# GroupNorm and attention block with a pipelined five-engine schedule: ordering the transposed-probability copies against the value products

A Trainium2 kernel in raw Bass, reviewed for correctness before it was run.

## The reference

~~~python
import numpy as np
import jax
import jax.numpy as jnp
def _softmax(x, axis=-1):
    return jax.nn.softmax(x, axis=axis)
def _gelu(x):
    return jax.nn.gelu(x, approximate=True)
def _silu(x):
    return jax.nn.silu(x)
def _sigmoid(x):
    return jax.nn.sigmoid(x)
def _layernorm(x, axis=-1, eps=1e-5):
    m = jnp.mean(x, axis=axis, keepdims=True)
    v = jnp.var(x, axis=axis, keepdims=True)
    return (x - m) / jnp.sqrt(v + eps)
def _scatter_add(tgt, idx, src, axis=0):
    return tgt.at[idx].add(src)
def _segment_sum(src, seg, n):
    return jax.ops.segment_sum(src, seg, n)
kernel_name = 'mk_conv_seq_d1_conv_nchw256_124839'
def setup_inputs(seed: int = 0):
    np.random.seed(seed)
    _w = jnp.asarray
    def _rec_inputs():
        import jax
        import jax.numpy as jnp
        _gk = jax.random.key(seed)
        x = 7.22e-05 + 1 * jax.random.normal(jax.random.fold_in(_gk, 1), (32, 256, 32, 32), jnp.float32)
        return x
    x = _rec_inputs()
    def _L0_conv_setup():
        import jax, jax.numpy as jnp
        import numpy as np
        EPS = 1e-05
        GROUPS = 8
        def group_norm(x, w, b):
            B, C, H, W = x.shape
            xg = x.reshape(B, GROUPS, C // GROUPS, H, W)
            mu = xg.mean(axis=(2, 3, 4), keepdims=True)
            var = xg.var(axis=(2, 3, 4), keepdims=True)
            xn = ((xg - mu) * jax.lax.rsqrt(var + EPS)).reshape(B, C, H, W)
            return xn * w[None, :, None, None] + b[None, :, None, None]
        key = jax.random.key(seed)
        ks = jax.random.split(key, 6)
        B, C, H, W = (32, 256, 32, 32)
        x = jax.random.normal(ks[0], (B, C, H, W), dtype=jnp.float32)
        norm_w = jnp.ones((C,), dtype=jnp.float32)
        norm_b = jnp.zeros((C,), dtype=jnp.float32)
        qkv_w = jax.random.normal(ks[1], (3 * C, C), dtype=jnp.float32) * C ** (-0.5)
        proj_w = jax.random.normal(ks[2], (C, C), dtype=jnp.float32) * C ** (-0.5)
        proj_b = jnp.zeros((C,), dtype=jnp.float32)
        return {'x': x, 'norm_w': norm_w, 'norm_b': norm_b, 'qkv_w': qkv_w, 'proj_w': proj_w, 'proj_b': proj_b}
    _L0_conv_all = _L0_conv_setup()
    _L0_conv_in = {k: v for k, v in _L0_conv_all.items() if k in ('norm_w', 'norm_b', 'qkv_w', 'proj_w', 'proj_b', )}
    del _L0_conv_all
    return {
        "x": x,
        "L0_conv_norm_w": _L0_conv_in["norm_w"],
        "L0_conv_norm_b": _L0_conv_in["norm_b"],
        "L0_conv_qkv_w": _L0_conv_in["qkv_w"],
        "L0_conv_proj_w": _L0_conv_in["proj_w"],
        "L0_conv_proj_b": _L0_conv_in["proj_b"],
    }
def reference(x, L0_conv_norm_w, L0_conv_norm_b, L0_conv_qkv_w, L0_conv_proj_w, L0_conv_proj_b):
    import jax
    import jax.numpy as jnp
    def _L0_conv_ref(x, norm_w, norm_b, qkv_w, proj_w, proj_b):
        import jax, jax.numpy as jnp
        import numpy as np
        EPS = 1e-05
        GROUPS = 8
        def group_norm(x, w, b):
            B, C, H, W = x.shape
            xg = x.reshape(B, GROUPS, C // GROUPS, H, W)
            mu = xg.mean(axis=(2, 3, 4), keepdims=True)
            var = xg.var(axis=(2, 3, 4), keepdims=True)
            xn = ((xg - mu) * jax.lax.rsqrt(var + EPS)).reshape(B, C, H, W)
            return xn * w[None, :, None, None] + b[None, :, None, None]
        B, C, H, W = x.shape
        N = H * W
        h = group_norm(x, norm_w, norm_b)
        qkv = jnp.einsum('oc,bchw->bohw', qkv_w, h)
        q, k, v = jnp.split(qkv, 3, axis=1)
        q = q.reshape(B, C, N).transpose(0, 2, 1)
        k = k.reshape(B, C, N)
        v = v.reshape(B, C, N).transpose(0, 2, 1)
        attn = jnp.einsum('bnc,bcm->bnm', q, k) * C ** (-0.5)
        attn = jax.nn.softmax(attn, axis=-1)
        out = jnp.einsum('bnm,bmc->bnc', attn, v)
        out = out.transpose(0, 2, 1).reshape(B, C, H, W)
        proj = jnp.einsum('oc,bchw->bohw', proj_w, out) + proj_b[None, :, None, None]
        return x + proj
    def _gn(v, G=32, eps=1e-5):
        B_, C_, H_, W_ = v.shape
        g = v.reshape(B_, G, C_ // G, H_, W_)
        m = jnp.mean(g, axis=(2, 3, 4), keepdims=True)
        s = jnp.var(g, axis=(2, 3, 4), keepdims=True)
        return ((g - m) / jnp.sqrt(s + eps)).reshape(v.shape)
    def _ln_c(v, eps=1e-6):
        m = jnp.mean(v, axis=1, keepdims=True)
        s = jnp.var(v, axis=1, keepdims=True)
        return (v - m) / jnp.sqrt(s + eps)
    def _ln_t(v, eps=1e-5):
        m = jnp.mean(v, axis=-1, keepdims=True)
        s = jnp.var(v, axis=-1, keepdims=True)
        return (v - m) / jnp.sqrt(s + eps)
    def _to_tokens(v):
        B_, C_, H_, W_ = v.shape
        return v.reshape(B_, C_, H_ * W_).transpose(0, 2, 1)
    def _from_tokens(t, like):
        B_, C_, H_, W_ = like.shape
        return t.transpose(0, 2, 1).reshape(B_, C_, H_, W_)
    x = _L0_conv_ref(x, L0_conv_norm_w, L0_conv_norm_b, L0_conv_qkv_w, L0_conv_proj_w, L0_conv_proj_b)
    return x
_drawn_inputs = setup_inputs
def setup_inputs(seed=0):
    import zlib
    import numpy as np
    out = dict(_drawn_inputs(seed))
    spreads = {'L0_conv_norm_w': (1.0, 0.2), 'L0_conv_norm_b': (0.0, 0.1), 'L0_conv_proj_b': (0.0, 0.1)}
    factors = {}
    for name, (base, spread) in spreads.items():
        noise = np.random.default_rng([zlib.crc32(name.encode()), seed]).standard_normal(out[name].shape)
        drawn = base * np.exp(spread * noise) if base else spread * noise
        out[name] = jnp.asarray(drawn.astype(out[name].dtype))
    for name, factor in factors.items():
        out[name] = (out[name] * factor).astype(out[name].dtype)
    return out
~~~

## The kernel before

This version failed with a data race:

~~~text
RaceCondition: Single-core race (core 0)
WRITE(pT_hi) without proper synchronization with prior op READ(pT_hi) which is PE instruction #300, but this WRITE is only synchronized with PE instructions through #294.
Prior Instruction I-2383 :  PE Matmult out=[dt.float32@ps_out_set+512:[[1024, 128], [1, 512]]] in=[dt.float32r@pT_hi_set+3072:[[8192, 128], [1, 512]], dt.float32r@val_lo_set+1664:[[2048, 128], [1, 128]]] start_tensor_calc=False stop_tensor_calc=False tile_size=(128, 128) tile_position=(0, 0) 
Current Instruction I-804 : ACT TensorCopy wait:S[pair_moved_0]>=512 out=[dt.float32r@pT_hi_set:[[8192, 128], [512, 8], [1, 128]]] in=[dt.float32@moved_set:[[4096, 128], [32, 8], [256, 4], [1, 32]]]  update:S[pT_hi_ready]++1
~~~

~~~python
from contextlib import ExitStack
import concourse.bass as bass
from concourse import mybir
ALU = mybir.AluOpType
ACT = mybir.ActivationFunctionType
AX_X = mybir.AxisListType.X
F32 = mybir.dt.float32
F32R = mybir.dt.float32r
P = 128
GROUPS = 8
EPS = 1e-5
DMA_INC = 16
BANK = 512
STEPS = 8
def positive(count):
    return not isinstance(count, int) or count > 0
def within(value, end):
    return not isinstance(value, int) or 0 <= value < end
def attention_block(nc, x, norm_w, norm_b, qkv_w, proj_w, proj_b, out):
    B, C, N = x.shape
    CT = C // P
    KB = N // P
    Q = 32
    QUARTERS = P // Q
    HALVES = N // BANK
    QB = BANK // P
    SCALE = float(C) ** -0.5
    GROUP = C // GROUPS
    OT = 3 * C // P
    LAST = B * STEPS
    assert KB == STEPS and HALVES == 2 and CT == 2 and P % GROUP == 0 and B % 2 == 0
    x_v = x.rearrange("b (t p) n -> b p t n", p=P)
    x_half = x.rearrange("b (t p) (h n) -> b h p t n", p=P, h=HALVES)
    out_half = out.rearrange("b (t p) (h n) -> b h p t n", p=P, h=HALVES)
    with ExitStack() as ctx:
        def sb(name, shape, dt=F32):
            return ctx.enter_context(nc.sbuf_tensor(name, shape, dt))
        def ps(name, shape):
            return ctx.enter_context(nc.psum_tensor(name, shape, F32))
        def sem(name):
            return ctx.enter_context(nc.semaphore(name))
        flipped = sb("flipped", [P, 2, 2, N])
        moved = sb("moved", [P, 2, 2, QUARTERS, N // QUARTERS])
        qkv_rows = flipped[:].rearrange("p a b n -> p (a b n)")[:, 0:OT * C].rearrange("p (t c) -> p t c", c=C)
        first_rows = moved[:].rearrange("p a b s n -> p (a b s n)")[:, 0:2 * CT * C].rearrange("p (t c) -> p t c", c=C)
        proj_rows = first_rows[:, 0:CT]
        projT = first_rows[:, CT:2 * CT]
        mixw_hi = sb("mixw_hi", [P, CT, C], F32R)
        mixw_lo = sb("mixw_lo", [P, CT, C], F32R)
        valw_hi = sb("valw_hi", [P, CT, C], F32R)
        valw_lo = sb("valw_lo", [P, CT, C], F32R)
        gain_w = sb("gain_w", [P, CT])
        gain_b = sb("gain_b", [P, CT])
        out_b = sb("out_b", [P, CT])
        ident = sb("ident", [P, P])
        group_mean = sb("group_mean", [P, P])
        minus_half = sb("minus_half", [P, CT])
        x_sb = sb("x_sb", [P, 2, CT, N])
        bn = sb("bn", [P, CT, HALVES, 6])
        chan = sb("chan", [P, CT, 2])
        mu = sb("mu", [P, 2, CT])
        dev = sb("dev", [P, CT])
        dev2 = sb("dev2", [P, CT])
        spread = sb("spread", [P, CT])
        var_eps = sb("var_eps", [P, CT])
        rstd = sb("rstd", [P, CT])
        gain = sb("gain", [P, CT])
        h_hi = sb("h_hi", [P, 2, CT, N], F32R)
        h_lo = sb("h_lo", [P, 2, CT, N], F32R)
        mix_hi = sb("mix_hi", [P, CT, N], F32R)
        mix_lo = sb("mix_lo", [P, CT, N], F32R)
        val_hi = sb("val_hi", [P, KB, C], F32R)
        val_lo = sb("val_lo", [P, KB, C], F32R)
        neg_max = sb("neg_max", [P, 2])
        row_sum = sb("row_sum", [P, 2])
        row_inv = sb("row_inv", [P, 2])
        probs = sb("probs", [P, 2, N])
        pT_hi = sb("pT_hi", [P, HALVES, KB, BANK], F32R)
        pT_lo = sb("pT_lo", [P, HALVES, KB, BANK], F32R)
        y = sb("y", [P, HALVES, CT, BANK])
        ps_scores = ps("ps_scores", [P, 2, N])
        ps_fold = ps_scores[:, 1].rearrange("p (w t c) -> p w t c", w=2, t=CT)
        ps_task = ps("ps_task", [P, 2, BANK])
        ps_out = ps("ps_out", [P, CT, BANK])
        qkv_loaded = sem("qkv_loaded")
        proj_loaded = sem("proj_loaded")
        vectors_loaded = sem("vectors_loaded")
        x_loaded = [sem("x_loaded_even"), sem("x_loaded_odd")]
        again_loaded = [sem("again_loaded_0"), sem("again_loaded_1")]
        stored = [sem("stored_0"), sem("stored_1")]
        zeroed = sem("zeroed")
        ident_ready = sem("ident_ready")
        half_ready = sem("half_ready")
        mean_zeroed = sem("mean_zeroed")
        const_ready = sem("const_ready")
        projT_done = sem("projT_done")
        projT_ready = sem("projT_ready")
        mixw_done = sem("mixw_done")
        valw_done = sem("valw_done")
        fold_hi = sem("fold_hi")
        fold_lo = sem("fold_lo")
        bn_ready = sem("bn_ready")
        chan_ready = sem("chan_ready")
        mean_done = sem("mean_done")
        dev_ready = sem("dev_ready")
        dev2_ready = sem("dev2_ready")
        spread_ready = sem("spread_ready")
        var_done = sem("var_done")
        var_ready = sem("var_ready")
        rstd_ready = sem("rstd_ready")
        gain_ready = sem("gain_ready")
        centred = sem("centred")
        h_hi_ready = sem("h_hi_ready")
        h_ready = sem("h_ready")
        task_done = sem("task_done")
        task_hi = sem("task_hi")
        task_lo = sem("task_lo")
        scores_done = sem("scores_done")
        max_ready = sem("max_ready")
        exp_done = sem("exp_done")
        inv_ready = sem("inv_ready")
        scaled = sem("scaled")
        flip_ready = sem("flip_ready")
        pair_moved = [sem(f"pair_moved_{k}") for k in range(STEPS // 2)]
        pT_hi_ready = sem("pT_hi_ready")
        pT_lo_ready = sem("pT_lo_ready")
        pv_done = sem("pv_done")
        y_ready = sem("y_ready")
        TASKS = [(0, "last", 3), (1, "mix", (0, 1)), (2, "mix", (1, 1)), (5, "values", 0), (5, "next", (0, 0)),
                 (6, "values", 1), (6, "next", (1, 0)), (7, "values", 2)]
        def tasks_of(b, i):
            exists = {"last": positive(b) and within(b - 1, B), "mix": within(b, B), "values": within(b, B),
                      "next": within(b + 1, B)}
            return [(k, kind, arg) for k, (at, kind, arg) in enumerate(TASKS) if at == i and exists[kind]]
        def task_count(g, i, k):
            return (g - i) + k + 2
        def task_target(kind, arg, mix, val):
            if kind in ("mix", "next"):
                tile, half = arg
                return mix[:, tile, half * BANK:(half + 1) * BANK]
            return val[:, 2 * arg:2 * arg + 2]
        def turned(pT, i):
            blk = i % STEPS
            return pT[:, blk // QB, :, (blk % QB) * P:(blk % QB + 1) * P].rearrange("p j (s r) -> p j s r", r=Q)
        def arrived(i):
            blk = i % STEPS
            return moved[:, blk // 2 % 2, blk % 2].rearrange("p s (j r) -> p j s r", r=Q)
        def held(eng, count):
            if not isinstance(count, int):
                eng.compute_val(count)
            return count
        def over_steps(eng, step):
            def image(b, odd, g, pair):
                for i in range(STEPS):
                    step(b, i, g + i, odd, pair)
            for b in range(2):
                image(b, b, b * STEPS, 0)
            with eng.Fori(1, B // 2 - 1) as pair:
                first = eng.snap(pair * (2 * STEPS))
                for odd in range(2):
                    image(pair * 2 + odd, odd, first + odd * STEPS, pair)
            for b in range(B - 2, B):
                image(b, b % 2, b * STEPS, b // 2)
            for i in range(STEPS + 1):
                step(B + i // STEPS, i % STEPS, B * STEPS + i, i // STEPS, (B + i // STEPS) // 2)
        block = ctx.enter_context(nc.Block())
        @block.sync
        def _(sp):
            def load_x(b, odd):
                sp.dma_start(x_sb[:, odd], x_v[b]).then_inc(x_loaded[odd], DMA_INC)
            load_x(0, 0)
            sp.dma_start(qkv_rows[:], qkv_w.rearrange("(t p) c -> p t c", p=P)).then_inc(qkv_loaded, DMA_INC)
            sp.dma_start(proj_rows[:], proj_w.rearrange("(t p) c -> p t c", p=P)).then_inc(proj_loaded, DMA_INC)
            for tile, vector in ((gain_w, norm_w), (gain_b, norm_b), (out_b, proj_b)):
                sp.dma_start(tile[:], vector.rearrange("(t p) -> p t", p=P),
                             allow_slow_non_contiguous=True).then_inc(vectors_loaded, DMA_INC)
            load_x(1, 1)
            def load_again(b, half):
                if positive(b):
                    sp.wait_ge(stored[half], DMA_INC * b)
                sp.dma_start(y[:, half], x_half[b, half]).then_inc(again_loaded[half], DMA_INC)
            def store(b, half):
                held(sp, b * (C * N) * 4)
                sp.wait_ge(y_ready, CT * (HALVES * b + half + 1))
                sp.dma_start(out_half[b, half], y[:, half]).then_inc(stored[half], DMA_INC)
            def step(b, i, g, odd, pair):
                if i == 0 and within(b + 2, B):
                    sp.wait_ge(h_ready, CT * (b + 1))
                    load_x(b + 2, odd)
                if i % 2 == 1 and within(g, LAST):
                    flips, splits = held(sp, g + 1), held(sp, g - 3)
                    sp.wait_ge(flip_ready, flips)
                    if positive(splits):
                        sp.wait_ge(pT_lo_ready, splits)
                    at = i // 2 % 2
                    for s in range(QUARTERS):
                        for d in range(QUARTERS):
                            sp.dma_start(moved[d * Q:(d + 1) * Q, at, :, s],
                                         flipped[s * Q:(s + 1) * Q, at, :, d * (N // QUARTERS):(d + 1) * (N // QUARTERS)]
                                         ).then_inc(pair_moved[i // 2], DMA_INC)
                if i == 2 and positive(b - 1):
                    store(b - 2, 1)
                if i == 2 and positive(b) and within(b - 1, B):
                    load_again(b - 1, 1)
                if i == 6 and positive(b):
                    store(b - 1, 0)
                if i == 6 and within(b, B):
                    load_again(b, 0)
            over_steps(sp, step)
            store(B - 1, 1)
            for half in range(HALVES):
                sp.wait_ge(stored[half], DMA_INC * B)
        @block.gpsimd
        def _(pool):
            nc.gpsimd.memset(ident[:], 0.0).then_inc(zeroed, 1)
            pool.wait_ge(zeroed, 1)
            nc.gpsimd.affine_select(out=ident[:], in_=ident[:], compare_op=ALU.not_equal, fill=1.0, base=0,
                                    pattern=[[-1, P]], channel_multiplier=1).then_inc(ident_ready, 1)
            def deviation(c):
                pool.wait_ge(var_ready, c + 1)
                if positive(c):
                    pool.wait_ge(gain_ready, c)
                nc.gpsimd.tensor_tensor(rstd[:], var_eps[:], minus_half[:], ALU.pow).then_inc(rstd_ready, 1)
            pool.wait_ge(half_ready, 1)
            deviation(0)
            def step(b, i, g, odd, pair):
                if i == 1 and within(b + 1, B):
                    deviation(b + 1)
            over_steps(pool, step)
        @block.scalar
        def _(act):
            act.wait_ge(projT_done, 1)
            nc.scalar.copy(projT, ps_scores[:, 0, 0:CT * C]).then_inc(projT_ready, 1)
            act.wait_ge(mixw_done, 1)
            nc.scalar.mul(mixw_hi[:], ps_fold[:, 0], SCALE).then_inc(fold_hi, 1)
            act.wait_ge(valw_done, 1)
            nc.scalar.copy(valw_hi[:], ps_fold[:, 1]).then_inc(fold_hi, 1)
            def task_high(g, i, k, kind, arg):
                act.wait_ge(task_done, task_count(g, i, k))
                nc.scalar.copy(task_target(kind, arg, mix_hi, val_hi), ps_task[:, k % 2]).then_inc(task_hi, 1)
            def norm_high(c, odd):
                act.wait_ge(vectors_loaded, 3 * DMA_INC)
                for t in range(CT):
                    act.wait_ge(centred, CT * c + t + 1)
                    nc.scalar.activation(h_hi[:, odd, t], x_sb[:, odd, t], ACT.Identity,
                                         bias=gain_b[:, t:t + 1]).then_inc(h_hi_ready, 1)
            norm_high(0, 0)
            for tile in range(CT):
                task_high(0, 0, tile - 1, "next", (tile, 0))
            def step(b, i, g, odd, pair):
                s = i % 2
                if within(g - 4, LAST):
                    pairs = (g - 4 - (i - 4) % STEPS) * (QUARTERS * QUARTERS * DMA_INC // STEPS)
                    act.wait_ge(pair_moved[(i - 4) % STEPS // 2], pairs + QUARTERS * QUARTERS * DMA_INC)
                    nc.scalar.copy(turned(pT_hi, i - 4), arrived(i - 4)).then_inc(pT_hi_ready, 1)
                if within(g, LAST):
                    act.wait_ge(max_ready, g + 1)
                    nc.scalar.activation(probs[:, s], ps_scores[:, s], ACT.Exp, bias=neg_max[:, s:s + 1],
                                         accum_out=row_sum[:, s:s + 1]).then_inc(exp_done, 1)
                    act.wait_ge(inv_ready, g + 1)
                    nc.scalar.mul(probs[:, s], probs[:, s], row_inv[:, s:s + 1]).then_inc(scaled, 1)
                for k, kind, arg in tasks_of(b, i):
                    task_high(g, i, k, kind, arg)
                if i == 2 and within(b + 1, B):
                    norm_high(b + 1, 1 - odd)
            over_steps(act, step)
        @block.vector
        def _(dve):
            nc.vector.memset(minus_half[:], -0.5).then_inc(half_ready, 1)
            nc.vector.memset(group_mean[:], 0.0).then_inc(mean_zeroed, 1)
            dve.wait_ge(mean_zeroed, 1)
            for k in range(P // GROUP):
                members = slice(k * GROUP, (k + 1) * GROUP)
                nc.vector.memset(group_mean[members, members], 1.0 / GROUP).then_inc(const_ready, 1)
            def channel_stats(c, odd, pair, t):
                if t == 0:
                    dve.wait_ge(x_loaded[odd], DMA_INC * (pair + 1))
                for k in range(HALVES):
                    nc.vector.bn_stats(bn[:, t, k], x_sb[:, odd, t, k * BANK:(k + 1) * BANK]).then_inc(bn_ready, 1)
                before = held(dve, c)
                all_stats = held(dve, HALVES * (CT * c + t + 1))
                dve.wait_ge(x_loaded[0], DMA_INC)
                if t == 0 and positive(c):
                    dve.wait_ge(spread_ready, before)
                dve.wait_ge(bn_ready, all_stats)
                nc.vector.bn_aggr(chan[:, t], bn[:, t]).then_inc(chan_ready, 1)
            def group_stats(c, odd, ps_mean):
                dve.wait_ge(mean_done, c + 1)
                nc.vector.tensor_tensor(dev[:], chan[:, :, 0], ps_mean, ALU.subtract).then_inc(dev_ready, 1)
                nc.vector.tensor_copy(mu[:, odd], ps_mean).then_inc(dev_ready, 1)
                dve.wait_ge(dev_ready, 2 * (c + 1))
                nc.vector.tensor_tensor(dev2[:], dev[:], dev[:], ALU.mult).then_inc(dev2_ready, 1)
                dve.wait_ge(dev2_ready, c + 1)
                nc.vector.tensor_tensor(spread[:], dev2[:], chan[:, :, 1], ALU.add).then_inc(spread_ready, 1)
            def group_var(c, ps_var):
                dve.wait_ge(var_done, c + 1)
                if positive(c):
                    dve.wait_ge(rstd_ready, c)
                nc.vector.tensor_scalar(var_eps[:], ps_var, EPS, None, ALU.add).then_inc(var_ready, 1)
            def centre(c, odd):
                dve.wait_ge(vectors_loaded, 3 * DMA_INC)
                dve.wait_ge(rstd_ready, c + 1)
                nc.vector.tensor_tensor(gain[:], rstd[:], gain_w[:], ALU.mult).then_inc(gain_ready, 1)
                dve.wait_ge(gain_ready, c + 1)
                for t in range(CT):
                    nc.vector.tensor_scalar(x_sb[:, odd, t], x_sb[:, odd, t], mu[:, odd, t:t + 1],
                                            gain[:, t:t + 1], ALU.subtract, ALU.mult).then_inc(centred, 1)
            def norm_low(c, odd, t):
                dve.wait_ge(h_hi_ready, CT * c + t + 1)
                nc.vector.scalar_tensor_tensor(h_lo[:, odd, t], x_sb[:, odd, t], gain_b[:, t:t + 1],
                                               h_hi[:, odd, t].bitcast(F32), ALU.add,
                                               ALU.subtract).then_inc(h_ready, 1)
            def task_low(g, i, k, kind, arg):
                dve.wait_ge(task_hi, task_count(g, i, k))
                nc.vector.tensor_tensor(task_target(kind, arg, mix_lo, val_lo), ps_task[:, k % 2],
                                        task_target(kind, arg, mix_hi, val_hi).bitcast(F32),
                                        ALU.subtract).then_inc(task_lo, 1)
            for t in range(CT):
                channel_stats(0, 0, 0, t)
            group_stats(0, 0, ps_out[:, 0, 0:CT])
            group_var(0, ps_out[:, 1, 0:CT])
            dve.wait_ge(fold_hi, 1)
            nc.vector.scalar_tensor_tensor(mixw_lo[:], ps_fold[:, 0], SCALE, mixw_hi[:].bitcast(F32),
                                           ALU.mult, ALU.subtract).then_inc(fold_lo, 1)
            dve.wait_ge(fold_hi, 2)
            nc.vector.tensor_tensor(valw_lo[:], ps_fold[:, 1], valw_hi[:].bitcast(F32),
                                    ALU.subtract).then_inc(fold_lo, 1)
            centre(0, 0)
            for t in range(CT):
                norm_low(0, 0, t)
            for t in range(CT):
                channel_stats(1, 1, 0, t)
            for tile in range(CT):
                task_low(0, 0, tile - 1, "next", (tile, 0))
            def residual(b, half):
                dve.wait_ge(pv_done, HALVES * b + half + 1)
                dve.wait_ge(again_loaded[half], DMA_INC * (b + 1))
                for t in range(CT):
                    nc.vector.scalar_tensor_tensor(y[:, half, t], ps_out[:, t], out_b[:, t:t + 1], y[:, half, t],
                                                   ALU.add, ALU.add).then_inc(y_ready, 1)
            def step(b, i, g, odd, pair):
                s = i % 2
                if i == 0 and positive(b - 1):
                    residual(b - 2, 1)
                if i == 4 and positive(b) and within(b - 1, B):
                    residual(b - 1, 0)
                if within(g, LAST):
                    dve.wait_ge(scores_done, g + 1)
                    nc.vector.tensor_reduce(neg_max[:, s:s + 1], ps_scores[:, s], AX_X, ALU.max,
                                            negate=True).then_inc(max_ready, 1)
                if within(g - 4, LAST):
                    dve.wait_ge(pT_hi_ready, g - 3)
                    nc.vector.tensor_tensor(turned(pT_lo, i - 4), arrived(i - 4), turned(pT_hi, i - 4).bitcast(F32),
                                            ALU.subtract).then_inc(pT_lo_ready, 1)
                if within(g, LAST):
                    dve.wait_ge(exp_done, g + 1)
                    nc.vector.reciprocal(row_inv[:, s:s + 1], row_sum[:, s:s + 1]).then_inc(inv_ready, 1)
                if i == 2 and within(b + 1, B):
                    centre(b + 1, 1 - odd)
                if i == 3 and within(b + 1, B):
                    for t in range(CT):
                        norm_low(b + 1, 1 - odd, t)
                if i in (5, 7) and within(b + 2, B):
                    channel_stats(b + 2, odd, pair + 1, (i - 5) // 2)
                if within(g, LAST):
                    dve.wait_ge(scaled, g + 1)
                    nc.vector.transpose(flipped[:, i // 2 % 2, s], probs[:, s]).then_inc(flip_ready, 1)
                for k, kind, arg in tasks_of(b, i):
                    task_low(g, i, k, kind, arg)
                if i == 0 and within(b + 1, B):
                    group_stats(b + 1, 1 - odd, ps_task[:, 1, 0:CT])
                if i == 1 and within(b + 1, B):
                    group_var(b + 1, ps_task[:, 0, 0:CT])
            over_steps(dve, step)
        @block.tensor
        def _(pe):
            def split_product(dst, weights, moving, start, stop):
                (w_hi, w_lo), (m_hi, m_lo) = weights, moving
                nc.tensor.matmul(dst, w_hi, m_hi, start=start, stop=False)
                nc.tensor.matmul(dst, w_hi, m_lo, start=False, stop=False)
                return nc.tensor.matmul(dst, w_lo, m_hi, start=False, stop=stop)
            pe.wait_ge(ident_ready, 1)
            pe.wait_ge(proj_loaded, DMA_INC)
            for k in range(CT):
                for t in range(CT):
                    at = k * C + t * P
                    last = nc.tensor.transpose(ps_scores[:, 0, at:at + P], proj_rows[:, t, k * P:(k + 1) * P], ident[:])
            last.then_inc(projT_done, 1)
            pe.wait_ge(qkv_loaded, DMA_INC)
            for c in range(CT):
                for t in range(CT):
                    last = nc.tensor.matmul(ps_fold[:, 0, c], qkv_rows[:, t, c * P:(c + 1) * P],
                                            qkv_rows[:, CT + t], start=(t == 0), stop=(t == CT - 1))
            last.then_inc(mixw_done, 1)
            pe.wait_ge(projT_ready, 1)
            for c in range(CT):
                for t in range(CT):
                    last = nc.tensor.matmul(ps_fold[:, 1, c], qkv_rows[:, 2 * CT + t, c * P:(c + 1) * P],
                                            projT[:, t], start=(t == 0), stop=(t == CT - 1))
            last.then_inc(valw_done, 1)
            def mean_over_groups(c, dst):
                pe.wait_ge(chan_ready, CT * (c + 1))
                nc.tensor.matmul(dst, group_mean[:], chan[:, :, 0], start=True, stop=True).then_inc(mean_done, 1)
            def var_over_groups(c, dst):
                pe.wait_ge(spread_ready, c + 1)
                nc.tensor.matmul(dst, group_mean[:], spread[:], start=True, stop=True).then_inc(var_done, 1)
            def task(k, kind, arg, odd):
                bank = ps_task[:, k % 2]
                if kind in ("mix", "next"):
                    tile, half = arg
                    chans = slice(tile * P, (tile + 1) * P)
                    cols = slice(half * BANK, (half + 1) * BANK)
                    for k in range(CT):
                        last = split_product(bank, (mixw_hi[:, k, chans], mixw_lo[:, k, chans]),
                                             (h_hi[:, odd, k, cols], h_lo[:, odd, k, cols]), k == 0, k == CT - 1)
                else:
                    for m in range(2):
                        keys = slice((2 * arg + m) * P, (2 * arg + m + 1) * P)
                        for k in range(CT):
                            last = split_product(bank[:, m * C:(m + 1) * C],
                                                 (h_hi[:, odd, k, keys], h_lo[:, odd, k, keys]),
                                                 (valw_hi[:, k], valw_lo[:, k]), k == 0, k == CT - 1)
                last.then_inc(task_done, 1)
            def keys_by_quarter(h, odd, k, half):
                return h[:, odd, k].rearrange("p (j d a) -> p d j a", d=QUARTERS, a=Q)[:, 2 * half:2 * half + 2]
            pe.wait_ge(const_ready, P // GROUP)
            mean_over_groups(0, ps_out[:, 0, 0:CT])
            var_over_groups(0, ps_out[:, 1, 0:CT])
            pe.wait_ge(fold_lo, 2)
            pe.wait_ge(h_ready, CT)
            for tile in range(CT):
                task(tile - 1, "next", (tile, 0), 0)
            def products(b, i, g):
                half, quarter = i // QB, i % QB
                if quarter == 0:
                    pe.wait_ge(pT_lo_ready, g - 4)
                    if positive(HALVES * (b - 1) + half):
                        pe.wait_ge(y_ready, CT * (HALVES * (b - 1) + half))
                if half == 0:
                    k = [k for k, (_, kind, arg) in enumerate(TASKS) if kind in ("values", "last") and arg == quarter][0]
                    pe.wait_ge(task_lo, task_count(g, i, k) - (0 if k == 0 else STEPS))
                for m in range(2 * quarter, 2 * quarter + 2):
                    for t in range(CT):
                        chans = slice(t * P, (t + 1) * P)
                        last = split_product(ps_out[:, t], (val_hi[:, m, chans], val_lo[:, m, chans]),
                                             (pT_hi[:, half, m], pT_lo[:, half, m]), m == 0, m == KB - 1)
                if quarter == QB - 1:
                    last.then_inc(pv_done, 1)
            def step(b, i, g, odd, pair):
                s = i % 2
                if within(g, LAST):
                    if i == 0:
                        pe.wait_ge(task_lo, g if positive(g) else CT)
                    if i == 4:
                        pe.wait_ge(task_lo, task_count(g, i, 2))
                    if positive(g - 1):
                        pe.wait_ge(exp_done, g - 1)
                    q = slice(i * P, (i + 1) * P)
                    for half in range(HALVES):
                        for k in range(CT):
                            last = split_product(ps_scores[:, s, half * BANK:(half + 1) * BANK],
                                                 (mix_hi[:, k, q], mix_lo[:, k, q]),
                                                 (keys_by_quarter(h_hi, odd, k, half),
                                                  keys_by_quarter(h_lo, odd, k, half)), k == 0, k == CT - 1)
                    last.then_inc(scores_done, 1)
                for k, kind, arg in tasks_of(b, i):
                    pe.wait_ge(task_lo, task_count(g, i, k) - 2)
                    if k == 1 and within(b + 1, B):
                        pe.wait_ge(dev_ready, 2 * (b + 2))
                    if k == 2 and within(b + 1, B):
                        pe.wait_ge(var_ready, b + 2)
                    if kind == "next":
                        pe.wait_ge(h_ready, CT * (b + 2))
                    task(k, kind, arg, odd if kind in ("mix", "values") else 1 - odd)
                if i == 0 and within(b + 1, B):
                    pe.wait_ge(task_lo, task_count(g, i, -1))
                    mean_over_groups(b + 1, ps_task[:, 1, 0:CT])
                if i == 1 and within(b + 1, B):
                    pe.wait_ge(task_lo, task_count(g, i, 0))
                    var_over_groups(b + 1, ps_task[:, 0, 0:CT])
                if within(g - STEPS, LAST):
                    products(b, i, g)
            over_steps(pe, step)
_INS = ["x", "L0_conv_norm_w", "L0_conv_norm_b", "L0_conv_qkv_w", "L0_conv_proj_w", "L0_conv_proj_b"]
def kernel(**inputs):
    import numpy as _np
    import concourse.bacc as _bacc
    from concourse import mybir as _mybir
    from concourse.bass_utils import run_bass_kernel_spmd as _run
    nc = _bacc.Bacc("TRN2", target_bir_lowering=False, num_devices=1)
    arrays, args = {}, []
    shape = inputs["x"].shape
    for name in _INS:
        a = _np.ascontiguousarray(inputs[name])
        if name == "x":
            a = a.reshape(shape[0], shape[1], shape[2] * shape[3])
        arrays[f"in_{name}_dram"] = a
        args.append(nc.dram_tensor(f"in_{name}_dram", a.shape, _mybir.dt.from_np(a.dtype), kind="ExternalInput").ap())
    flat = (shape[0], shape[1], shape[2] * shape[3])
    args.append(nc.dram_tensor("out_dram", flat, _mybir.dt.float32, kind="ExternalOutput").ap())
    attention_block(nc, *args)
    r = _run(nc, [arrays], core_ids=[0])
    return r.results[0]["out_dram"].reshape(shape)
~~~

## The change

The kernel runs group norm, folded QKV and projection weights, softmax attention and the residual for 32 images, using hi/lo float32r splits on the PE. It pipelines eight query blocks per image across the engines with hand-placed semaphores. The change makes ScalarE wait on `pv_done` before it starts refilling a half of `pT_hi`, so that the value products of the previous image have finished reading that half. One wait per half suffices, because the later three copies into the half follow it in ScalarE's program order.

~~~diff
--- before.py
+++ after.py
@@ -250,8 +250,10 @@
             def step(b, i, g, odd, pair):
                 s = i % 2
                 if within(g - 4, LAST):
                     pairs = (g - 4 - (i - 4) % STEPS) * (QUARTERS * QUARTERS * DMA_INC // STEPS)
+                    if i % QB == 0 and positive(HALVES * b + i // QB - 2):
+                        act.wait_ge(pv_done, HALVES * b + i // QB - 2)
                     act.wait_ge(pair_moved[(i - 4) % STEPS // 2], pairs + QUARTERS * QUARTERS * DMA_INC)
                     nc.scalar.copy(turned(pT_hi, i - 4), arrived(i - 4)).then_inc(pT_hi_ready, 1)
                 if within(g, LAST):
                     act.wait_ge(max_ready, g + 1)
~~~

## The check

The check is the build for the chip, then a run in the instruction-level simulator with its race detector on. The run must end, and the outputs must be finite and agree with the reference within bounds. The ways it can end:

A. it passes
B. a data race: two accesses to the same memory (SBUF, PSUM or DRAM) that nothing orders, a PSUM bank conflict among them
C. a semaphore race: a wait that different increments can meet, or an increment or clear that is not ordered with a wait and can change what the wait sees
D. deadlock or hang: instructions wait on each other for ever, whether the build finds the cycle, the simulator stops, or the run times out
E. NaN or inf turns up in an output or on the way
F. wrong values: finite, but they differ from the reference by more than the check allows
G. a read of memory that was never written or still holds another tile's data, or an access out of bounds
H. the build refuses the kernel: no space, an operand or instruction that the hardware rules do not allow, or a check of the builder such as low-precision accumulation
I. the chip stops the program with an error

## The review, before the run

**The changed wait.** ScalarE at step (b, i) copies block g-4. Steps i=0..3 fill half 1 with image b-1, and i=4..7 fill half 0 with image b.
- PE raises `pv_done` at the end of steps (b, 3) and (b, 7), reaching 2b-1 and 2b.
- Refilling half 1 at (b, 0) needs the products of (b-1, 7), which is 2b-2. Refilling half 0 at (b, 4) needs those of (b, 3), which is 2b-1.
- `HALVES * b + i // QB - 2` gives exactly 2b-2 and 2b-1. `positive` skips the first fill of each half. The tail (32, 0) asks for 62, which PE reaches at (31, 7).
- The reported race was step g=12 against PE #300. `pv_done`=1 falls on #306, so it is covered.
- `pT_lo` follows through `dve.wait_ge(pT_hi_ready, g - 3)`.
- The wait adds no cycle. Products (b, 0..3) need only `pT_lo` of image b-1, `residual(b-2, 1)` and earlier `task_lo` counts.

**Other reuse, checked safe.**
- `flipped`: overwritten after `pT_hi_ready` g-3, which implies that pair's DMAs landed.
- `moved`: SP waits `pT_lo_ready` g-3 before refilling.
- `val`: each values task follows, on PE, the products that last read its key blocks.
- `h`: ScalarE rewrites a slot at (b, 2), after it has waited for the "last" task of (b, 0).
- `ps_out`: waits `y_ready`. `y`: `stored`, `again_loaded` and `y_ready` alternate with one transfer in flight.
- `ps_scores`: waits `exp_done` g-1. The mean and var results in `ps_task` are held by `dev_ready` and `var_ready`.
- `x_sb` reload waits `h_ready`; the `x_loaded` counts match `pair`.
- PSUM takes 4+2+2 = 8 banks, and SBUF is about 170 KiB per partition.
- Key order through `keys_by_quarter`, the 32x32 transpose and the 16 DMAs returns key j*128+d*32+a to partition d*32+a. The weight folds and softmax are algebraically right.

**Task counters, which deserve the least trust.** `task_count` returns `(g - i) + k + 2`, where k is the index in `TASKS`. That assumes every earlier entry of the image ran.
- Startup runs two tasks. Image 0 omits "last" (k=0), and the startup pair makes up for it: k=1 gives 3.
- Images 1 to 30 run eight each, so 2 + 7 + 240 = 249 before image 31.
- In image 31, `"next": within(b + 1, B)` is `within(32, 32)`, which is False. Entries k=4 and k=6 are dropped, but `enumerate` keeps the original k for the rest.
- k=0, 1, 2, 3 bring `task_done` to 250, 251, 252, 253, matching the waits.
- At (31, 6), k=5 runs. PE waits `task_lo` ≥ 255-2 = 253, which is met, and raises `task_done` to 254.
- ScalarE runs `act.wait_ge(task_done, task_count(g, i, k))` = 248+5+2 = 255. It has 254 and stops. `task_hi` and `task_lo` stay at 253.
- PE can pass the scores of (31, 7), since `exp_done` ≥ 254 is met by the exp of (31, 5) and earlier. It then reaches k=7 and waits `task_lo` ≥ 257-2 = 255, which needs ScalarE to move.
- The only increment that could give 255 is that k=7 task. ScalarE waits for PE, and PE waits through VectorE for ScalarE.

Nothing else increments `task_done`: `last.then_inc(task_done, 1)` fires once per executed task. Image 31 is traced with plain integers, so the filter really drops the two entries. The earlier version stopped at g=12 and never reached g=254.

**Build.** The new dynamic wait has the same form as those on VectorE and PE, so a refusal is unlikely.

Chances: A 3%, B 5%, C 1%, D 86%, E 1%, F 1%, G 1%, H 2%, I 0%.

Forecast: D

## The result

The version deadlocked.

~~~text
DeadlockException: Deadlock detected!
simulate(): machine quiescent with 52 timeline(s) still parked — deadlock:
  core 0 I-1189: parked on SemWait { wait: SyncWait { sync_type: semaphore, id: 133, ant_name: Some("task_done"), wait_mode: sem_ge_imm, wait_value: Some(255), wait_reg: None }, receive_overhead_ns: 8 }
  core 0 I-1191: parked on DeviceAcquire { device: Engine { engine: Activation, component: WAIT_STAGE }, role: OTHER, parts: DeviceParts { mask: 65535, mode: 0 } }
  core 0 I-1193: parked on DeviceAcquire { device: Engine { engine: Activation, component: WAIT_STAGE }, role: OTHER, parts: DeviceParts { mask: 65535, mode: 0 } }
  core 0 I-1195: parked on DeviceAcquire { device: Engine { engine: Activation, component: WAIT_STAGE }, role: OTHER, parts: DeviceParts { mask: 65535, mode: 0 } }
  core 0 I-1197: parked on DeviceAcquire { device: Engine { engine: Activation, component: WAIT_STAGE }, role: OTHER, parts: DeviceParts { mask: 65535, mode: 0 } }
  core 0 I-1199: parked on DeviceAcquire { device: Engine { engine: Activation, component: WAIT_STAGE }, role: OTHER, parts: DeviceParts { mask: 65535, mode: 0 } }
  core 0 I-2018: parked on SemWait { wait: SyncWait { sync_type: semaphore, id: 134, ant_name: Some("task_hi"), wait_mode: sem_ge_imm, wait_value: Some(255), wait_reg: None }, receive_overhead_ns: 7 }
  core 0 I-2020: parked on DeviceAcquire { device: Engine { engine: DVE, component: WAIT_STAGE }, role: OTHER, parts: DeviceParts { mask: 65535, mode: 0 } }
  core 0 I-2022: parked on DeviceAcquire { device: Engine { engine: DVE, component: WAIT_STAGE }, role: OTHER, parts: DeviceParts { mask: 65535, mode: 0 } }
  core 0 I-2024: parked on DeviceAcquire { device: Engine { engine: DVE, component: WAIT_STAGE }, role: OTHER, parts: DeviceParts { mask: 65535, mode: 0 } }
  core 0 I-2026: parked on DeviceAcquire { device: Engine { engine: DVE, component: WAIT_STAGE }, role: OTHER, parts: DeviceParts { mask: 65535, mode: 0 } }
  core 0 I-2028: parked on DeviceAcquire { device: Engine { engine: DVE, component: WAIT_STAGE }, role: OTHER, parts: DeviceParts { mask: 65535, mode: 0 } }
  core 0 I-2030: parked on DeviceAcquire { device: Engine { engine: DVE, component: WAIT_STAGE }, role: OTHER, parts: DeviceParts { mask: 65535, mode: 0 } }
  core 0 I-3793: parked on DeviceAcquire { device: Engine { engine: PE, component: WAIT_STAGE }, role: OTHER, parts: DeviceParts { mask: 65535, mode: 0 } }
[cut]
~~~

## The repair

A later version passed the same check. Against the failing version:

~~~diff
--- before.py
+++ after.py
@@ -132,8 +132,15 @@
             exists = {"last": positive(b) and within(b - 1, B), "mix": within(b, B), "values": within(b, B),
                       "next": within(b + 1, B)}
             return [(k, kind, arg) for k, (at, kind, arg) in enumerate(TASKS) if at == i and exists[kind]]
-        def task_count(g, i, k):
-            return (g - i) + k + 2
+        def left_out(b, k):
+            following = [n for n, (_, kind, _) in enumerate(TASKS) if kind == "next"]
+            if not isinstance(b, int) or b < B - 1:
+                return 0
+            return len([n for n in following if b == B or n < k])
+        def task_count(b, first, k):
+            return first + k + 2 - left_out(b, k)
+        def bank_of(b, k):
+            return (k - left_out(b, k)) % 2
         def task_target(kind, arg, mix, val):
             if kind in ("mix", "next"):
                 tile, half = arg
@@ -235,9 +242,9 @@
             nc.scalar.mul(mixw_hi[:], ps_fold[:, 0], SCALE).then_inc(fold_hi, 1)
             act.wait_ge(valw_done, 1)
             nc.scalar.copy(valw_hi[:], ps_fold[:, 1]).then_inc(fold_hi, 1)
-            def task_high(g, i, k, kind, arg):
-                act.wait_ge(task_done, task_count(g, i, k))
-                nc.scalar.copy(task_target(kind, arg, mix_hi, val_hi), ps_task[:, k % 2]).then_inc(task_hi, 1)
+            def task_high(b, first, k, kind, arg):
+                act.wait_ge(task_done, task_count(b, first, k))
+                nc.scalar.copy(task_target(kind, arg, mix_hi, val_hi), ps_task[:, bank_of(b, k)]).then_inc(task_hi, 1)
             def norm_high(c, odd):
                 act.wait_ge(vectors_loaded, 3 * DMA_INC)
                 for t in range(CT):
@@ -262,7 +269,7 @@
                     act.wait_ge(inv_ready, g + 1)
                     nc.scalar.mul(probs[:, s], probs[:, s], row_inv[:, s:s + 1]).then_inc(scaled, 1)
                 for k, kind, arg in tasks_of(b, i):
-                    task_high(g, i, k, kind, arg)
+                    task_high(b, g - i, k, kind, arg)
                 if i == 2 and within(b + 1, B):
                     norm_high(b + 1, 1 - odd)
             over_steps(act, step)
@@ -312,9 +319,9 @@
                 nc.vector.scalar_tensor_tensor(h_lo[:, odd, t], x_sb[:, odd, t], gain_b[:, t:t + 1],
                                                h_hi[:, odd, t].bitcast(F32), ALU.add,
                                                ALU.subtract).then_inc(h_ready, 1)
-            def task_low(g, i, k, kind, arg):
-                dve.wait_ge(task_hi, task_count(g, i, k))
-                nc.vector.tensor_tensor(task_target(kind, arg, mix_lo, val_lo), ps_task[:, k % 2],
+            def task_low(b, first, k, kind, arg):
+                dve.wait_ge(task_hi, task_count(b, first, k))
+                nc.vector.tensor_tensor(task_target(kind, arg, mix_lo, val_lo), ps_task[:, bank_of(b, k)],
                                         task_target(kind, arg, mix_hi, val_hi).bitcast(F32),
                                         ALU.subtract).then_inc(task_lo, 1)
             for t in range(CT):
@@ -368,7 +375,7 @@
                     dve.wait_ge(scaled, g + 1)
                     nc.vector.transpose(flipped[:, i // 2 % 2, s], probs[:, s]).then_inc(flip_ready, 1)
                 for k, kind, arg in tasks_of(b, i):
-                    task_low(g, i, k, kind, arg)
+                    task_low(b, g - i, k, kind, arg)
                 if i == 0 and within(b + 1, B):
                     group_stats(b + 1, 1 - odd, ps_task[:, 1, 0:CT])
                 if i == 1 and within(b + 1, B):
@@ -406,8 +413,8 @@
             def var_over_groups(c, dst):
                 pe.wait_ge(spread_ready, c + 1)
                 nc.tensor.matmul(dst, group_mean[:], spread[:], start=True, stop=True).then_inc(var_done, 1)
-            def task(k, kind, arg, odd):
-                bank = ps_task[:, k % 2]
+            def task(turn, kind, arg, odd):
+                bank = ps_task[:, turn]
                 if kind in ("mix", "next"):
                     tile, half = arg
                     chans = slice(tile * P, (tile + 1) * P)
@@ -431,7 +438,7 @@
             pe.wait_ge(fold_lo, 2)
             pe.wait_ge(h_ready, CT)
             for tile in range(CT):
-                task(tile - 1, "next", (tile, 0), 0)
+                task((tile - 1) % 2, "next", (tile, 0), 0)
             def products(b, i, g):
                 half, quarter = i // QB, i % QB
                 if quarter == 0:
@@ -440,7 +447,7 @@
                         pe.wait_ge(y_ready, CT * (HALVES * (b - 1) + half))
                 if half == 0:
                     k = [k for k, (_, kind, arg) in enumerate(TASKS) if kind in ("values", "last") and arg == quarter][0]
-                    pe.wait_ge(task_lo, task_count(g, i, k) - (0 if k == 0 else STEPS))
+                    pe.wait_ge(task_lo, task_count(b, g - i, 0) if k == 0 else task_count(b - 1, g - i - STEPS, k))
                 for m in range(2 * quarter, 2 * quarter + 2):
                     for t in range(CT):
                         chans = slice(t * P, (t + 1) * P)
@@ -454,7 +461,7 @@
                     if i == 0:
                         pe.wait_ge(task_lo, g if positive(g) else CT)
                     if i == 4:
-                        pe.wait_ge(task_lo, task_count(g, i, 2))
+                        pe.wait_ge(task_lo, task_count(b, g - i, 2))
                     if positive(g - 1):
                         pe.wait_ge(exp_done, g - 1)
                     q = slice(i * P, (i + 1) * P)
@@ -466,19 +473,19 @@
                                                   keys_by_quarter(h_lo, odd, k, half)), k == 0, k == CT - 1)
                     last.then_inc(scores_done, 1)
                 for k, kind, arg in tasks_of(b, i):
-                    pe.wait_ge(task_lo, task_count(g, i, k) - 2)
+                    pe.wait_ge(task_lo, task_count(b, g - i, k) - 2)
                     if k == 1 and within(b + 1, B):
                         pe.wait_ge(dev_ready, 2 * (b + 2))
                     if k == 2 and within(b + 1, B):
                         pe.wait_ge(var_ready, b + 2)
                     if kind == "next":
                         pe.wait_ge(h_ready, CT * (b + 2))
-                    task(k, kind, arg, odd if kind in ("mix", "values") else 1 - odd)
+                    task(bank_of(b, k), kind, arg, odd if kind in ("mix", "values") else 1 - odd)
                 if i == 0 and within(b + 1, B):
-                    pe.wait_ge(task_lo, task_count(g, i, -1))
+                    pe.wait_ge(task_lo, task_count(b, g - i, -1))
                     mean_over_groups(b + 1, ps_task[:, 1, 0:CT])
                 if i == 1 and within(b + 1, B):
-                    pe.wait_ge(task_lo, task_count(g, i, 0))
+                    pe.wait_ge(task_lo, task_count(b, g - i, 0))
                     var_over_groups(b + 1, ps_task[:, 0, 0:CT])
                 if within(g - STEPS, LAST):
                     products(b, i, g)
~~~

## Which parts matter

Each of these was run through the same check:

- the repair without its part at lines 409 to 434 (from `def task(k, kind, arg, odd):`) of the failing version: passed the check
- only the part of the repair at lines 135 to 136 (from `def task_count(g, i, k):`) of the failing version: was refused by the build ("ValueError: I-2297: sem-ge-imm wait on semaphore #135 (task_lo) compares with -3, which the hardware reads as unsigned 4294967293. A wait value must be between 0 and 2147483647. /   line 511, in kernel: r = _run(nc, [arrays], core_ids=[0])")
- only the part of the repair at lines 409 to 434 (from `def task(k, kind, arg, odd):`) of the failing version: was refused by the build ("IndexError: index 2 for dimension 1 is out of range [0, 2) for [128, 2, 512]. Note bass does not support negative indexing. /   line 157, in over_steps: image(b, b, b * STEPS, 0) /   line 155, in image: step(b, i, g + i, odd, pair)")
- only the part of the repair at lines 443 to 457 (from `pe.wait_ge(task_lo, task_count(g, i, k) - (0 if k == 0 else STEPS))`) of the failing version: was refused by the build ("ValueError: I-2398: sem-ge-imm wait on semaphore #135 (task_lo) compares with -5, which the hardware reads as unsigned 4294967291. A wait value must be between 0 and 2147483647. /   line 504, in kernel: r = _run(nc, [arrays], core_ids=[0])")
- the repair without its part at lines 443 to 457 (from `pe.wait_ge(task_lo, task_count(g, i, k) - (0 if k == 0 else STEPS))`) of the failing version: was refused by the build ("ValueError: I-2301: sem-ge-imm wait on semaphore #135 (task_lo) compares with -3, which the hardware reads as unsigned 4294967293. A wait value must be between 0 and 2147483647. /   line 511, in kernel: r = _run(nc, [arrays], core_ids=[0])")
- the repair without its part at lines 469 to 481 (from `pe.wait_ge(task_lo, task_count(g, i, k) - 2)`) of the failing version: was refused by the build ("IndexError: index 2 for dimension 1 is out of range [0, 2) for [128, 2, 512]. Note bass does not support negative indexing. /   line 164, in over_steps: image(b, b, b * STEPS, 0) /   line 162, in image: step(b, i, g + i, odd, pair)")

## Why

**The fault.** `task_count` returns `(g - i) + k + 2`, where `k` is an index into `TASKS`. From image 1 on, that equals the running number of the task only if every earlier entry of the image ran. `tasks_of` drops entries, and `enumerate` keeps the original `k` for those left.

- Startup runs two tasks. Image 0 lacks "last" and runs seven, so 9 are done when it ends. Images 1 to 30 run eight each, which makes 249.
- Image 31 has no successor: `"next": within(b + 1, B)` is `within(32, 32)`, False. Entries `k=4` and `k=6` vanish.
- Entries 0 to 3 bring the count to 250..253, as the waits expect. Entry `k=5`, at step 6, brings it to 254, but its readers wait for 248 + 5 + 2 = 255.

**The cycle, in code order.**
- PE at (31, 6) passes `task_count(g, i, k) - 2` = 253 and runs `k=5`, so `task_done` is 254. At (31, 7) it issues the scores, then reaches `k=7`, where its wait on `task_lo` for 257 - 2 = 255 stands before that task's matmuls.
- ScalarE, in the tasks of (31, 6), waits for `task_done` ≥ 255. Only the matmuls of `k=7` could supply it. This is the parked I-1189.
- VectorE, in the same step, waits for `task_hi` ≥ 255 (I-2018), which needs ScalarE. `task_lo` stays at 253, so PE waits too.

The printed values of 255 on both semaphores match. PE's own semaphore wait is not among the lines printed before the cut; it is read from the code.

**The change under review.** The added wait on `pv_done` is not in the cycle, and the repair keeps it. The reported race was at step g=12, so that run ended long before image 31.

**What the repair does.** `left_out` subtracts the dropped "next" entries, so `task_count` becomes 254 for `k=5`, 255 for `k=7` and 256 for the "last" task at (32, 0). The call sites pass `b` and the image's first step. This cures the arithmetic.

The `products` line is part of the cure. In the tail, the old form would ask for 257 at (32, 2) and 258 at (32, 3), while only 256 tasks exist.

`bank_of` must go with the counts. PE's "minus 2" wait assumes that consecutive tasks alternate banks. With corrected counts but `k % 2`, entries 3 and 5 would both use bank 1, while entry 5 waited only for 252 and entry 3 is number 253. PE could then overwrite a bank still being read. Counts without `bank_of` were not run.

**What the part runs decide.**
- The repair without lines 409 to 434 passed. The callers already pass 0 or 1, so the old `k % 2` gives the same bank, and the startup value -1 gives 1 either way. That part is tidying.
- The other five runs were refused because signatures and call sites no longer matched. Old `products` calls on the new `task_count` give 0 + 3 + 2 - 8 = -3. New calls on the old function give 1 - 8 + 0 + 2 = -5 at (1, 3). Raw `k` values reach a `ps_task` index of 2. These refusals show that signatures and their call sites must change together; they do not test each edit against the deadlock.
- The two `mean_over_groups` and `var_over_groups` waits run only for b < 31, and the `i == 4` wait uses `k=2`. Their values do not change.

## On a chip

A chip would hang as well, because the counters come from the code alone and the one task that could raise `task_done` to 255 stands behind a PE wait that cannot be met. The Trainium skill's page "Debugging Trainium Hangs" lists an unsatisfiable set of semaphore waits as a cause of kernel hangs.

## The review in hindsight

The review named the cause and chose the right letter. The deciding step was counting tasks that actually execute against the index used in the wait: "Entries k=4 and k=6 are dropped, but `enumerate` keeps the original k for the rest." Its 254 against 255 fits the tool's message for `task_done`. It also closed the loop by placing PE's `k=7` wait before the only increment that could help.

It was equally sound on the change itself. Its instruction count for the new wait, `pv_done`=1 on #306, agrees with counting the matmuls from the start to step (1, 3).

One figure is wrong: "SBUF is about 170 KiB per partition". The two `pT` buffers alone take 64 KiB, and the declared tiles sum to about 201 KiB. That still fits the roughly 208 KiB usable, so the conclusion held with far less margin than stated.

It stopped at the first cycle. The tail waits of 257 and 258 in `products` would have shown that correcting the counts at (31, 6) and (31, 7) alone is not enough.

## What to carry to other kernels

When a semaphore target is computed from a position in a schedule table, count the entries that really execute in the first, last and drain trips, because a filtered table leaves gaps in the index. Do the same for every other consumer of that index, such as later waits with an offset and the choice of a double-buffered bank. After a change that removes an early race, trace the trips the earlier run never reached.
